# A change to a kernel

A Trainium2 kernel in Tile for eight cores. Each change is traced through the code before it is run; then its result is given, and at the end why.

## The inputs

From the reference program:

~~~python
kernel_name = 'mk_recurrent_d1_jaxref_r4_e20291'
~~~

The reference program's inputs, by name, type and shape, before any split over the cores:

~~~text
L0_attn_x: bfloat16 [4, 2048, 256]
L0_attn_W_in: bfloat16 [256, 264]
L0_attn_b_in: bfloat16 [264]
L0_attn_W_g: bfloat16 [264, 8]
L0_attn_b_g: bfloat16 [8]
L0_attn_W_out: bfloat16 [264, 256]
L0_attn_b_out: bfloat16 [256]
L0_ffn_wg: bfloat16 [32, 256]
L0_ffn_w1: bfloat16 [32, 256, 256]
L0_ffn_w2: bfloat16 [32, 256, 256]
L0_ffn_w3: bfloat16 [32, 256, 256]
L0_ffn_sw1: bfloat16 [256, 256]
L0_ffn_sw2: bfloat16 [256, 256]
L0_ffn_sw3: bfloat16 [256, 256]
~~~

## The kernel

This version passes the check below. Parts that the changes do not touch are left out, as marked.

~~~python
from concourse import mybir
import concourse.bass as bass
from concourse.libnrt import PhysicalAddress, logical_to_physical_core_id
from concourse.replica_groups import get_dma_mask_from_physical
BF = mybir.dt.bfloat16
F16 = mybir.dt.float16
F32 = mybir.dt.float32
U16 = mybir.dt.uint16
U32 = mybir.dt.uint32
I32 = mybir.dt.int32
OP = mybir.AluOpType
AF = mybir.ActivationFunctionType
AX = mybir.AxisListType
NT = 8
E = 32
NG = 4
W = 48
GS = E * W
GC = GS // 128
GP = GS + 16
NBD = 4
NC = NG * GC + 1
DB = NG * GS
CAP = 1280
XD = NG * GP
NW = NG * W
def input_shard_spec():
    return {"L0_attn_x": (("core_a", "core_b"), "hbm", None)}
def kernel(tc, ins, outs):
    nc = tc.nc
    V, S, P, T, SY = nc.vector, nc.scalar, nc.gpsimd, nc.tensor, nc.sync
# ... lines 32 to 35 left out
    with tc.tile_pool(name="c", bufs=1) as cp, \
         tc.tile_pool(name="k", bufs=3) as kp, \
         tc.tile_pool(name="ph", bufs=4, space=bass.MemoryType.PSUM) as php, \
         tc.tile_pool(name="po", bufs=2, space=bass.MemoryType.PSUM) as pop, \
         tc.tile_pool(name="pm", bufs=2, space=bass.MemoryType.PSUM) as pmp:
        def big(name):
            return php.tile([128, 512], F32, name=name, tag="big")
        def mid(name):
            return pmp.tile([128, 512], F32, name=name, tag="mid")
        def c(shape, dt, name):
            return cp.tile(shape, dt, name=name)
# ... lines 47 to 50 left out
        S.dma_start(out=wg_sb[:], in_=g("L0_ffn_wg"))
        wpc = tc.tile_pool(name="w", bufs=1)
        wp = wpc.__enter__()
        w13 = wp.tile([128, E, 2, 512], BF, name="w13")
        w2 = wp.tile([128, E, 2, 256], BF, name="w2")
        def load_experts(e0):
            for ee in range(e0, e0 + 4, 2):
                pr = slice(ee, ee + 2)
                SY.dma_start(out=w13[:, pr, :, 0:256], in_=g("L0_ffn_w1")[pr].rearrange("e (k p) h -> p (e k) h", p=128))
                SY.dma_start(out=w13[:, pr, :, 256:512], in_=g("L0_ffn_w3")[pr].rearrange("e (k p) h -> p (e k) h", p=128))
            es = slice(e0, e0 + 4)
            SY.dma_start(out=w2[:, es], in_=g("L0_ffn_w2")[es].rearrange("e (k p) h -> p (e k) h", p=128))
# ... lines 63 to 84 left out
        for e0 in range(4, E, 4):
            load_experts(e0)
        def iota(shape, pattern, dt, name, base=0, cm=0):
            t = c(shape, dt, name)
            P.iota(t[:], pattern, base=base, channel_multiplier=cm, allow_small_or_imprecise_dtypes=True)
            return t
        rp1 = tc.tile_pool(name="r1", bufs=1)
        r1 = rp1.__enter__()
        rp = tc.tile_pool(name="r", bufs=1)
        r = rp.__enter__()
        order = tc.manual_schedule(engines={mybir.EngineType.DVE, mybir.EngineType.PE, mybir.EngineType.Activation, mybir.EngineType.Pool})
        order.__enter__()
        allp = c([128, 8, 40], F32, "allp")
        alls = c([8, 8, 16], F32, "alls")
        xch = tc.collective(replica_groups=[list(range(8))], shared_outs=[allp[:], alls[:]], sems=2)
        cc = xch.__enter__()
# ... lines 101 to 107 left out
        ident16 = c([128, 128], F16, "ident16")
# ... lines 109 to 133 left out
        g1536 = iota([128, NT, 4], [[GS, NG], [0, 8]], F32, "g1536")
# ... lines 135 to 137 left out
        stx = c([33, 1024], BF, "stx")
# ... lines 139 to 141 left out
        wgf = r.tile([128, 2, 32], F32, name="wgf")
# ... lines 143 to 145 left out
        wgb = r.tile([128, 2, 32], BF, name="wgb")
# ... lines 147 to 164 left out
        sqj = kp.tile([128, 512], BF, name="sqj", tag="ash", bufs=2)
# ... lines 166 to 172 left out
        V.tensor_tensor(out=pd16[:], in0=pidx[:], in1=pm16[:], op=OP.subtract)
        sel16 = c([128, 128], F16, "sel16")
        V.tensor_scalar(sel16[:], io_m16[:].rearrange("p a b -> p (a b)"), pm16[:], None, OP.is_equal)
        ph1 = c([128, 1, 8], F16, "ph1")
# ... lines 177 to 197 left out
        P.tensor_tensor(out=nmr[:], in0=mean[:], in1=mean[:], op=OP.mult)
        P.tensor_tensor(out=ve[:], in0=ve[:], in1=nmr[:], op=OP.subtract)
        P.tensor_tensor(out=rstd[:], in0=ve[:], in1=mhalf[:], op=OP.pow)
        P.tensor_tensor(out=nmr[:], in0=mean[:], in1=rstd[:], op=OP.mult)
# ... lines 202 to 209 left out
        d4 = r.tile([128, NT, 4], F32, name="d4")
        P.tensor_tensor(out=d4[:], in0=m8[:, :, 0:4], in1=m8[:, :, 0:1].to_broadcast([128, NT, 4]), op=OP.subtract)
        P.tensor_tensor(out=d4[:], in0=d4[:], in1=rstd[:].unsqueeze(2).to_broadcast([128, NT, 4]), op=OP.mult)
        dz = lg
        P.tensor_tensor(out=dz[:], in0=lg[:], in1=m8[:, :, 0:1].to_broadcast([128, NT, E]), op=OP.subtract)
        P.tensor_tensor(out=dz[:], in0=dz[:], in1=rstd[:].unsqueeze(2).to_broadcast([128, NT, E]), op=OP.mult)
# ... lines 216 to 225 left out
        for k in range(2):
            T.transpose(pwt2[:].bitcast(BF)[0:8, 128 * k:128 * k + 128], win[:, k, 256:264], ident[:])
        S.copy(winT2[:], pwt2[:].bitcast(BF)[0:8, 0:256])
        hb0 = c([8, 1], F32, "hb0")
        P.tensor_scalar(hb0[:], bg_c[:], 0.5, None, OP.mult)
# ... lines 231 to 240 left out
        oh = r1.tile([128, NT, E, 4], BF, name="oh")
        V.tensor_tensor(out=oh[:], in0=ioek[:].unsqueeze(1).to_broadcast([128, NT, E, 4]),
                        in1=ei[:].unsqueeze(2).to_broadcast([128, NT, E, 4]), op=OP.is_equal)
        M2 = r.tile([128, NT, E, 2], BF, name="M2")
        V.tensor_tensor(out=M2[:], in0=oh[:, :, :, 0:2], in1=oh[:, :, :, 2:4], op=OP.add)
        M = r.tile([128, NT, E], BF, name="M")
        V.tensor_tensor(out=M[:], in0=M2[:, :, :, 0], in1=M2[:, :, :, 1], op=OP.add)
        M4 = M[:].rearrange("p (g t) e -> p g t e", t=2)
        pcnt = mid("pcnt")
        for t in range(2):
            T.matmul(pcnt[:, 0:NG * E], lhsT=ones[:], rhs=M4[:, :, t, :], start=(t == 0), stop=(t == 1))
        def prefix(dst, extra):
            dv = dst[:, 0:256].rearrange("p (g t e) -> p g t e", t=2, e=E)
            T.matmul(dst[:, 0:256], lhsT=tri[:], rhs=M[:].rearrange("p t e -> p (t e)"), start=True, stop=False)
            if extra:
                T.matmul(dst[:, 0:256], lhsT=ones16[:], rhs=baser[:].rearrange("p t e -> p (t e)"), start=False, stop=False)
            T.matmul(dv[:, :, 1, :], lhsT=ones[:], rhs=M4[:, :, 0, :], start=False, stop=True)
            return dv
        posv = prefix(big("pos"), False)
        pos2v = prefix(big("pos2"), True)
        bc = lambda ap: ap.unsqueeze(2).to_broadcast([128, NG, 2, E])
        cell = c([128, NG, E], F32, "cell")
        V.tensor_copy(cell[:].rearrange("p g e -> p (g e)"), pcnt[:, 0:NG * E])
        V.tensor_reduce(pay[:, 0:E], cell[:].rearrange("p g e -> p e g"), AX.X, OP.add)
        cc.remote_dma_broadcast_einops(allp[:], pay[:], remote_sem=cc.sems[0], repeat="R p f -> S p R f")
        cc.wait_inc(cc.sems[0], 16, acquire=[allp[:]])
        nb = r.tile([128, NG * E], I32, name="nb")
        s1 = r1.tile([128, NG, 2, E], F32, name="s1")
        V.tensor_scalar(nb[:], cell[:].rearrange("p g e -> p (g e)"), 31.0 - W, 0.0, OP.add, OP.max)
        V.tensor_scalar(nb[:], nb[:], 0x7E0, None, OP.bitwise_and)
        V.tensor_tensor_scan(ovp[:, 1:], onesf[:], nb[:], 0.0, OP.mult, OP.add)
        D = r.tile([128, NG, 2, E], F32, name="D")
        V.tensor_tensor(out=D[:], in0=K2[:], in1=bc(ovp[:, 0:NG * E].rearrange("p (g e) -> p g e", e=E)), op=OP.add)
        V.scalar_tensor_tensor(s1[:], posv, float(W), D[:], OP.is_ge, OP.mult)
        V.tensor_tensor(out=s1[:], in0=s1[:], in1=pos2v, op=OP.add)
        s1v = s1[:].rearrange("p g t e -> p (g t) e")
        sm = r1.tile([128, NT, E, 4], F32, name="sm", tag="sh")
        V.tensor_tensor(out=sm[:], in0=oh[:], in1=s1v.unsqueeze(3).to_broadcast([128, NT, E, 4]), op=OP.mult)
        slot = r.tile([128, NT, 4], I32, name="slot")
        with nc.allow_low_precision(reason="one nonzero term per sum, small integers"):
            V.tensor_reduce(slot[:], sm[:].rearrange("p t e k -> p t k e"), AX.X, OP.add)
        slf = slot[:].rearrange("p a b -> p (a b)")
        pci = r.tile([128, 2, 32], I32, name="pci")
        V.tensor_scalar(pci[:, 0, :], slf, 127, None, OP.bitwise_and)
        V.tensor_scalar(pci[:, 1, :], slf, 0x3F80, None, OP.bitwise_and)
        pc = r.tile([128, 2, 32], F16, name="pc")
        V.tensor_copy(pc[:], pci[:])
        Eb = r.tile([128, GC + 1, 32], F16, name="Eb")
        V.tensor_tensor(out=Eb[:], in0=ioE[:], in1=pc[:, 1, :].unsqueeze(1).to_broadcast([128, GC + 1, 32]), op=OP.is_equal)
        Rt0 = r1.tile([128, GC + 1, 32], F16, name="Rt0", tag="sh")
        Rt = r.tile([128, GC + 1, 32], F16, name="Rt")
        V.tensor_tensor(out=Rt0[:, 0:GC], in0=Eb[:, 0:GC], in1=tokl[:].rearrange("p a b c -> p (a b c)").unsqueeze(1).to_broadcast([128, GC, 32]), op=OP.mult)
        V.tensor_tensor(out=Rt0[:, GC], in0=Eb[:, GC], in1=tokb[:].rearrange("p a b -> p (a b)"), op=OP.mult)
        PP = r.tile([128, 4, 128, 8], F16, name="PP")
        for q in range(4):
            V.tensor_tensor(out=PP[:, q], in0=ioP[:], in1=pc[:, 0, 8 * q:8 * q + 8].unsqueeze(1).to_broadcast([128, 128, 8]), op=OP.is_equal)
        tab = c([128, 1024, 2], BF, "tab")
        for h in range(2):
            for k in range(2):
                pt = big("pt2")
                ptb = pt[:].bitcast(BF)
                for t in range(4):
                    T.transpose(ptb[:, 128 * t:128 * t + 128], xn[:, 4 * h + t, 128 * k:128 * k + 128], ident[:])
                S.copy(tab[:, 512 * h:512 * h + 512, k], ptb[:, 0:512])
        wc = c([128, 2, 256], BF, "wc")
        pwc = big("pwc")
        for k in range(2):
            for ck in range(2):
                T.matmul(pwc[:, 256 * k:256 * k + 256], lhsT=winT[:, ck, 128 * k:128 * k + 128], rhs=wout[:, ck, :], start=(ck == 0), stop=(ck == 1))
        S.copy(wc[:].rearrange("p a b -> p (a b)"), pwc[:])
        wgc = c([128, 2, 8], BF, "wgc")
        pgc = big("pgc")
        for k in range(2):
            for ck in range(3):
                lt = winT[:, ck, 128 * k:128 * k + 128] if ck < 2 else winT2[:, 128 * k:128 * k + 128]
                rh = wgat[:, ck, :] if ck < 2 else wgat[0:8, 2, :]
                T.matmul(pgc[:, 8 * k:8 * k + 8], lhsT=lt, rhs=rh, start=(ck == 0), stop=(ck == 2))
        S.copy(wgc[:].rearrange("p a b -> p (a b)"), pgc[:, 0:16])
        pgb = big("pgb")
        for ck in range(3):
            lt = wgat[:, ck, :] if ck < 2 else wgat[0:8, 2, :]
            rh = bin_c[:, ck:ck + 1] if ck < 2 else bin_c[0:8, 2:3]
            T.matmul(pgb[0:8, 0:1], lhsT=lt, rhs=rh, start=(ck == 0), stop=(ck == 2))
        hbg = c([8, 1], F32, "hbg")
        S.activation(hbg[:], pgb[0:8, 0:1], AF.Identity, bias=hb0[:], scale=0.5)
        pbr = big("pbr")
        for ck in range(2):
            T.matmul(pbr[0:33, 0:256], lhsT=bl[:, ck, :], rhs=wout[:, ck, :], start=(ck == 0), stop=False)
        T.matmul(pbr[0:33, 0:256], lhsT=e32[:], rhs=bout_r[:], start=False, stop=True)
        S.copy(wout2[:], pbr[0:33, 0:256])
        SY.dma_start(out=wout2[0:8, :], in_=g("L0_attn_W_out")[256:264, :])
        for h in range(2):
            SY.dma_start(out=x_sb[:, 4 * h:4 * h + 4, :], in_=x[512 * h:512 * h + 512, :].rearrange("(n p) d -> p n d", p=128))
        posS = r1.tile([128, NG, 2, E], F32, name="posS")
        S.activation(posS[:], posv, AF.Copy, scale=32768.0)
        P.memset(stx[:], 0.0)
        P.memset(stx[32:33, :], 1.0)
        gate_f = c([128, 1024], F32, "gate")
        gate = gate_f[0:8, :]
        u = c([8, 1024], BF, "u")
        for h in range(2):
            hs_ = slice(512 * h, 512 * h + 512)
            si = kp.tile([8, 512], BF, name="si", tag="ash", bufs=2)
            pg = big("pg")
            psi = big("psi")
            for k in range(2):
                T.matmul(pg[0:8, :], lhsT=wgc[:, k, :], rhs=tab[:, hs_, k], start=(k == 0), stop=(k == 1))
            for k in range(2):
                T.matmul(psi[0:8, :], lhsT=win[:, k, 256:264], rhs=tab[:, hs_, k], start=(k == 0), stop=(k == 1))
            S.activation(gate[:, hs_], pg[0:8, :], AF.Tanh, bias=hbg[:], scale=0.5)
            S.activation(u[:, hs_], gate[:, hs_], AF.Copy, bias=0.5, scale=-0.5)
            S.activation(gate[:, hs_], gate[:, hs_], AF.Copy, bias=0.5, scale=0.5)
            S.activation(si[:], psi[0:8, :], AF.Identity, bias=bsi[:])
            P.tensor_tensor(out=u[:, hs_], in0=si[:], in1=u[:, hs_], op=OP.mult)
        def lists(dst, rt):
            for q in range(32):
                gq = q // 8
                T.matmul(dst[:, gq * (GC + 1):(gq + 1) * (GC + 1)], lhsT=PP[:, gq, :, q % 8], rhs=rt[:, :, q], start=(q % 8 == 0), stop=(q % 8 == 7))
            return dst[:, 0:NG * (GC + 1)].rearrange("p (g c) -> p g c", c=GC + 1)
        pL = lists(mid("pL"), Rt0)
        T2 = r.tile([128, NC, 8], F16, name="T2")
        V.tensor_tensor(out=T2[:, 0:NC - 1, :].rearrange("p (g c) f -> p g c f", g=NG), in0=pL[:, :, 0:GC].unsqueeze(3).to_broadcast([128, NG, GC, 8]),
                        in1=ph1[:].unsqueeze(1).to_broadcast([128, NG, GC, 8]), op=OP.mult)
        ldyn = c([128, 1], F32, "ldyn")
        V.tensor_reduce(ldyn[:], pL[:, :, GC], AX.X, OP.add)
        V.tensor_scalar(T2[:, NC - 1, :], ph1[:, 0, :], ldyn[:], None, OP.mult)
        pI = mid("pI")
        T.matmul(pI[:, 0:NC * 8], lhsT=sel16[:], rhs=T2[:].rearrange("p a b -> p (a b)"), start=True, stop=True)
        idx = c([128, NC * 8 + 16], U16, "idx")
        P.memset(idx[:, NC * 8:], 0)
        V.tensor_copy(idx[:, 0:NC * 8], pI[:, 0:NC * 8])
        xe = c([128, XD + 144, 2], BF, "xe")
        tabu = tab[:].rearrange("p n k -> p (n k)").bitcast(U32).rearrange("p (n k) -> p n k", k=1)
        xeu = xe[:].rearrange("p n k -> p (n k)").bitcast(U32).rearrange("p (n k) -> p n k", k=1)
        for h in range(4):
            for gg in range(NG):
                o, n = h * GS // 4, GS // 4
                P.indirect_copy(xeu[:, gg * GP + o:gg * GP + o + n, :], tabu[:, 256 * gg:256 * gg + 256, :], idx[:, (gg * GS + o) // 16:(gg * GS + o + n) // 16], True)
        P.indirect_copy(xeu[:, XD:XD + 132, :], tabu, idx[:, DB // 16:DB // 16 + 9], True)
        xev = xe[:, 0:XD, :].rearrange("p (g n) k -> p g n k", g=NG)
        P.memset(xev[:, :, GS:, :], 0.0)
        hs = c([128, 2, 1024], BF, "hs")
        def shared_up(h):
            ts = slice(512 * h, 512 * h + 512)
            for hk in range(2):
                p1 = big("p1")
                p3 = big("p3")
                for k in range(2):
                    T.matmul(p1[:], lhsT=sw13[:, k, 128 * hk:128 * hk + 128], rhs=tab[:, ts, k], start=(k == 0), stop=(k == 1))
                for k in range(2):
                    T.matmul(p3[:], lhsT=sw13[:, k, 256 + 128 * hk:256 + 128 * hk + 128], rhs=tab[:, ts, k], start=(k == 0), stop=(k == 1))
                a = kp.tile([128, 512], BF, name="ash", bufs=2)
                S.activation(a[:], p1[:], AF.Silu)
                if h:
                    V.tensor_tensor(out=hs[:, hk, ts], in0=p3[:], in1=a[:], op=OP.mult)
                else:
                    S.copy(hs[:, hk, ts], p3[:])
                    P.tensor_tensor(out=hs[:, hk, ts], in0=hs[:, hk, ts], in1=a[:], op=OP.mult)
        shared_up(0)
        den = r.tile([128, NT], F32, name="den")
        Z = r.tile([128, NT], F32, name="Z")
        V.tensor_reduce(den[:], d4[:], AX.X, OP.add)
        V.tensor_reduce(Z[:], dz[:], AX.X, OP.add)
        V.scalar_tensor_tensor(den[:], Z[:], 1e-9, den[:], OP.mult, OP.add)
        V.reciprocal(den[:], den[:])
        w4 = r.tile([128, NT, 4], F16, name="w4")
        V.tensor_tensor(out=w4[:], in0=d4[:], in1=den[:].unsqueeze(2).to_broadcast([128, NT, 4]), op=OP.mult)
        V.tensor_tensor(out=Rt[:], in0=Eb[:], in1=w4[:].rearrange("p a b -> p (a b)").unsqueeze(1).to_broadcast([128, GC + 1, 32]), op=OP.mult)
        pW = lists(mid("pW"), Rt)
        wL = c([128, NG, GC], F16, "wL")
        V.tensor_copy(wL[:], pW[:, :, 0:GC])
        wdyn = c([128, 1], F32, "wdyn")
        V.tensor_reduce(wdyn[:], pW[:, :, GC], AX.X, OP.add)
        order.__exit__(None, None, None)
        rp.__exit__(None, None, None)
        shared_up(1)
        ltm = c([128, 8, 8], F32, "ltm")
        V.tensor_scalar(ltm[:], dlt[:], 0.0, None, OP.is_gt)
        prm = c([128, 8, 8], F32, "prm")
        V.tensor_scalar(prm[:], dlt[:], 1.0, None, OP.is_equal)
        V.tensor_tensor(out=prm[:], in0=prm[:], in1=odd[:].rearrange("p a b c -> p (a b) c"), op=OP.mult)
        msk = c([128, 2, 8], F32, "msk")
        V.tensor_copy(msk[:, 0:1, :], ltm[:, bass.ds(pid, 1), :])
        V.tensor_copy(msk[:, 1:2, :], prm[:, bass.ds(pid, 1), :])
        eo = r1.tile([1, NBD, NG * E], F32, name="eo")
        V.tensor_tensor(out=eo[:], in0=jr[:].unsqueeze(2).to_broadcast([1, NBD, NG * E]),
                        in1=ovp[0:1, 1:].unsqueeze(1).to_broadcast([1, NBD, NG * E]), op=OP.is_ge)
        ef = r1.tile([1, NBD], F32, name="ef")
        V.tensor_reduce(ef[:], eo[:], AX.X, OP.add)
        efi = r1.tile([1, NBD], I32, name="efi")
        V.tensor_scalar(efi[:], ef[:], float(NG * E - 1), None, OP.min)
        eid = c([1, NBD], I32, "eid")
        V.tensor_scalar(eid[:], efi[:], E - 1, None, OP.bitwise_and)
        sc1 = r1.tile([8, 1024], F32, name="sc1", tag="sh")
        V.tensor_tensor_scan(sc1[:], gate, u[:], 0.0, OP.mult, OP.add)
        pay2 = c([8, 16], F32, "pay2")
        V.memset(pay2[:], 0.0)
        V.tensor_copy(pay2[:, 0:1], sc1[:, 1023:1024])
        cc.remote_dma_broadcast_einops(alls[:], pay2[:], remote_sem=cc.sems[1], repeat="R p f -> S p R f")
        cc.wait_inc(cc.sems[1], 16, acquire=[alls[:]])
        xch.__exit__(None, None, None)
        ini8 = c([8, 8], F32, "ini8")
        V.tensor_tensor(out=ini8[:], in0=alls[:, :, 0], in1=msk[0:8, 1, :], op=OP.mult)
        ini = c([8, 1], F32, "ini")
        V.tensor_reduce(ini[:], ini8[:], AX.X, OP.add)
        sc2 = r1.tile([8, 1024], F32, name="sc2", tag="sh")
        for h in range(4):
            hs_ = slice(256 * h, 256 * h + 256)
            V.tensor_tensor_scan(sc2[:, hs_], gate[:, hs_], u[:, hs_], ini[:] if h == 0 else sc2[:, 256 * h - 1:256 * h], OP.mult, OP.add)
        S.copy(stx[0:8, :], sc2[:])
        pfx3 = r1.tile([128, E, 8], F32, name="pfx3")
        V.tensor_tensor(out=pfx3[:], in0=allp[:, :, 0:E].rearrange("p r e -> p e r"), in1=msk[:, 0:1, :].to_broadcast([128, E, 8]), op=OP.mult)
        pfx = c([128, E], F32, "pfx")
        V.tensor_reduce(pfx[:], pfx3[:], AX.X, OP.add)
        pfg = r1.tile([128, NG, E], F32, name="pfg")
        P.tensor_scalar(pfg[:, 0, :], pfx[:], 32768.0, -32768.0 * (CAP - 1), OP.mult, OP.add)
        P.tensor_scalar(cell[:], cell[:], 32768.0, None, OP.mult)
        for gg in range(1, NG):
            P.tensor_tensor(out=pfg[:, gg, :], in0=pfg[:, gg - 1, :], in1=cell[:, gg - 1, :], op=OP.add)
        P.tensor_tensor(out=posS[:], in0=posS[:], in1=bc(pfg[:]), op=OP.add)
        P.tensor_scalar(posS[:], posS[:], 0.0, None, OP.max)
        P.tensor_tensor(out=posS[:], in0=posS[:], in1=s1[:], op=OP.add)
        sm2 = r1.tile([128, NT, E, 4], F32, name="sm2", tag="sh")
        P.tensor_tensor(out=sm2[:], in0=oh[:], in1=posS[:].rearrange("p g t e -> p (g t) e").unsqueeze(3).to_broadcast([128, NT, E, 4]), op=OP.mult)
        gs = r1.tile([128, NT, 4], F32, name="gs")
        V.tensor_reduce(gs[:], sm2[:].rearrange("p t e k -> p t k e"), AX.X, OP.add)
        V.tensor_tensor(out=gs[:], in0=gs[:], in1=g1536[:], op=OP.subtract)
        gf = r1.tile([128, 32], F16, name="gf")
        V.tensor_scalar(gf[:], gs[:].rearrange("p a b -> p (a b)"), float(GS), None, OP.min)
        T3 = r1.tile([128, 32, 8], F16, name="T3")
        V.tensor_tensor(out=T3[:], in0=gf[:].unsqueeze(2).to_broadcast([128, 32, 8]), in1=ph1[:].to_broadcast([128, 32, 8]), op=OP.mult)
        pJ = mid("pJ")
        T.matmul(pJ[:, 0:256], lhsT=sel16[:], rhs=T3[:].rearrange("p a b -> p (a b)"), start=True, stop=True)
        gidx = c([128, 256], U16, "gidx")
        V.tensor_copy(gidx[:], pJ[:, 0:256])
        pK = mid("pK")
        for gg in range(NG):
            T.matmul(pK[0:1, 4 * gg:4 * gg + 4], lhsT=gf[:, 8 * gg + 7:8 * gg + 8], rhs=ident16[:, 124:128], start=True, stop=True)
        gl = c([1, 16], I32, "gl")
        V.tensor_copy(gl[:], pK[0:1, 0:16])
        opc = tc.tile_pool(name="o", bufs=1, reuse_waits="tile")
        o_ = opc.__enter__()
        wbc = o_.tile([128, NG, GS], F16, name="wbc")
        accx = gate_f[:].bitcast(BF).rearrange("p (t d) -> p t d", d=256)
        P.memset(gate_f[:], 0.0)
        s_sb = xT[:].rearrange("p a b -> p (a b)").rearrange("p (t d) -> p t d", d=256)
        def attn_out(t):
            ps = mid("ps")
            tsl = slice(128 * t, 128 * t + 128)
            for k in range(2):
                T.matmul(ps[:, 0:256], lhsT=tab[:, tsl, k], rhs=wc[:, k, :], start=(k == 0), stop=False)
            T.matmul(ps[:, 0:256], lhsT=stx[:, tsl], rhs=wout2[:], start=False, stop=True)
            S.copy(s_sb[:, t, :], ps[:, 0:256])
        hTd = o_.tile([128, NBD, 2, 128], BF, name="hTd")
        V.memset(hTd[:], 0.0)
        ydyn = o_.tile([128, 256], BF, name="ydyn")
        ld8 = o_.tile([128, NT], F32, name="ld8")
        V.tensor_scalar(ld8[:], t128[:], ldyn[:], -1.0, OP.subtract, OP.mult)
        def act_mul(p1, p3, n, o):
            a = kp.tile([128, 2 * NW], BF, name="a")
            S.activation(a[:, 0:n], p1[:, 0:n], AF.Silu)
            return a
        def up(e):
            p1, p3 = big("p1"), big("p3")
            for m, pp in ((0, p1), (1, p3)):
                for hk in range(2):
                    o = m * 256 + hk * 128
                    for k in range(2):
                        T.matmul(pp[:, NW * hk:NW * hk + NW], lhsT=w13[:, e, k, o:o + 128], rhs=xev[:, :, W * e:W * e + W, k], start=(k == 0), stop=(k == 1))
            hT = kp.tile([128, 2, NW], BF, name="hT")
            a = kp.tile([128, 2 * NW], BF, name="a")
            S.activation(a[:], p1[:, 0:2 * NW], AF.Silu)
            V.tensor_tensor(out=hT[:].rearrange("p a b -> p (a b)"), in0=p3[:, 0:2 * NW], in1=a[:], op=OP.mult)
            return hT
        def weights(cc):
            for gg in range(NG):
                pw = mid("pw")
                for i in range(4):
                    T.matmul(pw[:, 128 * i:128 * i + 128], lhsT=wL[:, gg, 4 * cc + i:4 * cc + i + 1].to_broadcast([128, 128]), rhs=ident16[:], start=True, stop=True)
                S.copy(wbc[:, gg, 512 * cc:512 * cc + 512], pw[:])
        def down(e, hT):
            po = pop.tile([128, 512], F32, name="po")
            for dk in range(2):
                for hk in range(2):
                    T.matmul(po[:, NW * dk:NW * dk + NW], lhsT=w2[:, e, hk, 128 * dk:128 * dk + 128], rhs=hT[:, hk, :], start=(hk == 0), stop=(hk == 1))
            y1 = o_.tile([128, NW], F32, name="y1", bufs=4)
            S.copy(y1[:], po[:, NW:2 * NW])
            for eng, dk, src in ((V, 0, po[:, 0:NW]), (P, 1, y1[:])):
                eng.tensor_tensor(out=xev[:, :, W * e:W * e + W, dk], in0=src.rearrange("p (g n) -> p g n", g=NG),
                                  in1=wbc[:, :, W * e:W * e + W], op=OP.mult)
        def dyn_up():
            p1, p3 = big("p1"), big("p3")
            regs = [T.value_load(eid[0:1, b:b + 1], min_val=0, max_val=E - 1) for b in range(NBD)]
            for b in range(NBD):
                for m, pp in ((0, p1), (1, p3)):
                    for hk in range(2):
                        o = m * 256 + hk * 128
                        for k in range(2):
                            T.matmul(pp[:, 128 * hk + 32 * b:128 * hk + 32 * b + 32], lhsT=w13[:, bass.ds(regs[b], 1), k, o:o + 128],
                                     rhs=xe[:, XD + 32 * b:XD + 32 * b + 32, k], start=(k == 0), stop=(k == 1))
            a = kp.tile([128, 2 * NW], BF, name="a")
            S.activation(a[:, 0:256], p1[:, 0:256], AF.Silu)
            for b in range(NBD):
                sl = lambda v: v.rearrange("p (h c) -> p h c", c=128)[:, :, 32 * b:32 * b + 32]
                V.tensor_tensor(out=hTd[:, b, :, 32 * b:32 * b + 32], in0=sl(p3[:, 0:256]), in1=sl(a[:, 0:256]), op=OP.mult)
            return regs
        def dyn_down(regs):
            po = pop.tile([128, 512], F32, name="po")
            for b in range(NBD):
                for hk in range(2):
                    T.matmul(po[:, 0:256], lhsT=hTd[:, b, hk, :], rhs=w2[:, bass.ds(regs[b], 1), hk, :],
                             start=(b == 0 and hk == 0), stop=(b == NBD - 1 and hk == 1))
            S.activation(ydyn[:], po[:, 0:256], AF.Copy, scale=wdyn[:])
        steps = [(up, down, e) for e in range(E)]
        steps.insert(26, (lambda e: dyn_up(), lambda e, h: dyn_down(h), None))
        prev = None
        for u_, d_, e in steps:
            if e in (0, 7, 17):
                weights((0, 7, 17).index(e))
            h = u_(e)
            if prev is not None:
                prev[0](prev[1], prev[2])
            prev = (d_, e, h)
        prev[0](prev[1], prev[2])
        for t in range(NT):
            attn_out(t)
        opc.__exit__(None, None, None)
        rp1.__exit__(None, None, None)
        wpc.__exit__(None, None, None)
        epc = tc.tile_pool(name="ev", bufs=1, reuse_waits="tile")
        ep = epc.__enter__()
        every = ep.tile([128, NT, 8, 256], BF, name="every")
        mine = ep.tile([128, NT, 256], BF, name="mine")
        G = [ep.tile([128, 1024, 2], BF, name=f"G{gg}") for gg in range(NG)]
        for t in range(NT):
            gg, t2 = divmod(t, 2)
            if t2 == 0:
                Gu = G[gg][:].rearrange("p n k -> p (n k)").bitcast(U32).rearrange("p (n k) -> p n k", k=1)
                P.indirect_copy(Gu[:, 0:1020, :], xeu[:, gg * GP:gg * GP + GS + 1, :], gidx[:, 64 * gg:64 * gg + 64], True)
                for i in range(4):
                    reg = S.value_load(gl[0:1, 4 * gg + i:4 * gg + i + 1], min_val=0, max_val=GS)
                    S.copy(G[gg][:, 1020 + i, :], xev[:, gg, bass.ds(reg, 1), :].rearrange("p a k -> p (a k)"))
            g2 = ep.tile([128, 2, 128, 2], BF, name="g2", bufs=3)
            gv = G[gg][:, 512 * t2:512 * t2 + 512, :].rearrange("p (k n) d -> p k n d", k=4)
            V.tensor_tensor(out=g2[:], in0=gv[:, 0:2], in1=gv[:, 2:4], op=OP.add)
            Ow = ep.tile([128, 128], BF, name="Ow", bufs=3)
            V.tensor_scalar(Ow[:], io128[:], ld8[:, t:t + 1], None, OP.is_equal)
            acc = pop.tile([128, 512], F32, name="acc", tag="po")
            tsl = slice(128 * t, 128 * t + 128)
            for hk in range(2):
                T.matmul(acc[:, 0:256], lhsT=hs[:, hk, tsl], rhs=sw2[:, hk, :], start=(hk == 0), stop=False)
            T.matmul(acc[:, 0:256], lhsT=ident[:], rhs=accx[:, t, :], start=False, stop=False)
            T.matmul(acc[:, 0:256], lhsT=Ow[:], rhs=ydyn[:], start=False, stop=False)
# ... lines 594 to 596 left out
            gt = kp.tile([128, 256], BF, name="gt")
            S.activation(gt[:], acc[:, 0:256], AF.Silu)
            V.tensor_tensor(out=gt[:], in0=gt[:], in1=s_sb[:, t, :], op=OP.mult)
            V.tensor_tensor(out=mine[:, t, :], in0=gt[:], in1=x_sb[:, t, :], op=OP.add)
        ov = out.rearrange("(r t p) d -> t p r d", r=8, p=128)
        NCH = 4
        TC = NT // NCH
        with tc.collective(replica_groups=[list(range(8))], shared_outs=[every[:]], sems=NCH) as cc:
            for arm in tc.SwitchCoreId([mybir.EngineType.Pool], n=128):
                rk = arm.logical % 8
                base = arm.logical - rk
                root = PhysicalAddress.from_phys(logical_to_physical_core_id(base, arm.node_id_4))
                if rk:
                    mask = get_dma_mask_from_physical(arm.pa.phys, root.phys)
                    for t in range(NT):
                        cc.remote_dma(every[:, t, rk, :], mine[:, t, :], remote_sem=cc.sems[t // TC], pid=root.pnc,
                                      routing_id=root.rid, dma_engine_mask=mask)
                else:
                    cc.wait_entry_barrier(synchronizes=[every[:]])
                    n = 0
                    for q in range(1, 8):
                        ph = logical_to_physical_core_id(base + q, arm.node_id_4)
                        n += bin(get_dma_mask_from_physical(ph, root.phys)).count("1")
                    for ch in range(NCH):
                        cc.wait_inc(cc.sems[ch], n * TC, acquire=[every[:, ch * TC:ch * TC + TC, 1:8, :]])
            pid_sp = SY.partition_id()
            with tc.If(pid_sp == 0):
                SY.dma_start(out=out[0:1024, :].rearrange("(t p) d -> p t d", p=128), in_=mine[:])
                for t in range(NT):
                    SY.dma_start(out=ov[t][:, 1:8, :], in_=every[:, t, 1:8, :])
        epc.__exit__(None, None, None)
~~~

## The check

Each version is built for the chip and then run in the instruction-level simulator with its race detector on. The run must end, and the outputs must be finite and agree with the reference within bounds. A version can fail by a data race, a semaphore race, a deadlock, NaN or inf, wrong values, a read of memory that it has not written, or a refusal by the build. The simulator fills memory that was never written with NaN and refuses most reads of bytes that still belong to an earlier tile. Tile gives a tile its slot at its first write; tiles of one tag take their slots in the order in which the code first writes them, while other ready work may be reordered; a deadlock over slots is found when the kernel is built. The race detector takes semaphore waits and drains, with what follows from them, as order. Queue order serves between TensorE's matmuls and transposes, except in the row-tile case below; on another engine it does not order a compute instruction's write after an earlier compute instruction's read, whatever the distance. It also counts as data races, when nothing orders them, two engines on one PSUM bank and 32-partition quadrant, reads included; two matmuls from different row tiles of one tiling mode into one bank and quadrant; and two Pool instructions in which different Q7 cores both read or both write the same 16 partitions, the cores being counted from each operand's start partition. A wait on an engine's compute instruction covers its earlier compute instructions. Most reads of SBUF or PSUM bytes last written under another tensor's name are refused, padding included.

## Change 1, to the kernel above

~~~diff
--- before.py
+++ after.py
@@ -302,6 +302,37 @@
                 for t in range(4):
                     T.transpose(ptb[:, 128 * t:128 * t + 128], xn[:, 4 * h + t, 128 * k:128 * k + 128], ident[:])
                 S.copy(tab[:, 512 * h:512 * h + 512, k], ptb[:, 0:512])
+        posS = r1.tile([128, NG, 2, E], F32, name="posS")
+        S.activation(posS[:], posv, AF.Copy, scale=32768.0)
+        P.memset(stx[:], 0.0)
+        P.memset(stx[32:33, :], 1.0)
+        def lists(dst, rt):
+            for q in range(32):
+                gq = q // 8
+                T.matmul(dst[:, gq * (GC + 1):(gq + 1) * (GC + 1)], lhsT=PP[:, gq, :, q % 8], rhs=rt[:, :, q], start=(q % 8 == 0), stop=(q % 8 == 7))
+            return dst[:, 0:NG * (GC + 1)].rearrange("p (g c) -> p g c", c=GC + 1)
+        pL = lists(mid("pL"), Rt0)
+        T2 = r.tile([128, NC, 8], F16, name="T2")
+        V.tensor_tensor(out=T2[:, 0:NC - 1, :].rearrange("p (g c) f -> p g c f", g=NG), in0=pL[:, :, 0:GC].unsqueeze(3).to_broadcast([128, NG, GC, 8]),
+                        in1=ph1[:].unsqueeze(1).to_broadcast([128, NG, GC, 8]), op=OP.mult)
+        ldyn = c([128, 1], F32, "ldyn")
+        V.tensor_reduce(ldyn[:], pL[:, :, GC], AX.X, OP.add)
+        V.tensor_scalar(T2[:, NC - 1, :], ph1[:, 0, :], ldyn[:], None, OP.mult)
+        pI = mid("pI")
+        T.matmul(pI[:, 0:NC * 8], lhsT=sel16[:], rhs=T2[:].rearrange("p a b -> p (a b)"), start=True, stop=True)
+        idx = c([128, NC * 8 + 16], U16, "idx")
+        P.memset(idx[:, NC * 8:], 0)
+        V.tensor_copy(idx[:, 0:NC * 8], pI[:, 0:NC * 8])
+        xe = c([128, XD + 144, 2], BF, "xe")
+        tabu = tab[:].rearrange("p n k -> p (n k)").bitcast(U32).rearrange("p (n k) -> p n k", k=1)
+        xeu = xe[:].rearrange("p n k -> p (n k)").bitcast(U32).rearrange("p (n k) -> p n k", k=1)
+        for h in range(4):
+            for gg in range(NG):
+                o, n = h * GS // 4, GS // 4
+                P.indirect_copy(xeu[:, gg * GP + o:gg * GP + o + n, :], tabu[:, 256 * gg:256 * gg + 256, :], idx[:, (gg * GS + o) // 16:(gg * GS + o + n) // 16], True)
+        P.indirect_copy(xeu[:, XD:XD + 132, :], tabu, idx[:, DB // 16:DB // 16 + 9], True)
+        xev = xe[:, 0:XD, :].rearrange("p (g n) k -> p g n k", g=NG)
+        P.memset(xev[:, :, GS:, :], 0.0)
         wc = c([128, 2, 256], BF, "wc")
         pwc = big("pwc")
         for k in range(2):
@@ -331,10 +362,6 @@
         SY.dma_start(out=wout2[0:8, :], in_=g("L0_attn_W_out")[256:264, :])
         for h in range(2):
             SY.dma_start(out=x_sb[:, 4 * h:4 * h + 4, :], in_=x[512 * h:512 * h + 512, :].rearrange("(n p) d -> p n d", p=128))
-        posS = r1.tile([128, NG, 2, E], F32, name="posS")
-        S.activation(posS[:], posv, AF.Copy, scale=32768.0)
-        P.memset(stx[:], 0.0)
-        P.memset(stx[32:33, :], 1.0)
         gate_f = c([128, 1024], F32, "gate")
         gate = gate_f[0:8, :]
         u = c([8, 1024], BF, "u")
@@ -351,34 +378,7 @@
             S.activation(u[:, hs_], gate[:, hs_], AF.Copy, bias=0.5, scale=-0.5)
             S.activation(gate[:, hs_], gate[:, hs_], AF.Copy, bias=0.5, scale=0.5)
             S.activation(si[:], psi[0:8, :], AF.Identity, bias=bsi[:])
-            P.tensor_tensor(out=u[:, hs_], in0=si[:], in1=u[:, hs_], op=OP.mult)
-        def lists(dst, rt):
-            for q in range(32):
-                gq = q // 8
-                T.matmul(dst[:, gq * (GC + 1):(gq + 1) * (GC + 1)], lhsT=PP[:, gq, :, q % 8], rhs=rt[:, :, q], start=(q % 8 == 0), stop=(q % 8 == 7))
-            return dst[:, 0:NG * (GC + 1)].rearrange("p (g c) -> p g c", c=GC + 1)
-        pL = lists(mid("pL"), Rt0)
-        T2 = r.tile([128, NC, 8], F16, name="T2")
-        V.tensor_tensor(out=T2[:, 0:NC - 1, :].rearrange("p (g c) f -> p g c f", g=NG), in0=pL[:, :, 0:GC].unsqueeze(3).to_broadcast([128, NG, GC, 8]),
-                        in1=ph1[:].unsqueeze(1).to_broadcast([128, NG, GC, 8]), op=OP.mult)
-        ldyn = c([128, 1], F32, "ldyn")
-        V.tensor_reduce(ldyn[:], pL[:, :, GC], AX.X, OP.add)
-        V.tensor_scalar(T2[:, NC - 1, :], ph1[:, 0, :], ldyn[:], None, OP.mult)
-        pI = mid("pI")
-        T.matmul(pI[:, 0:NC * 8], lhsT=sel16[:], rhs=T2[:].rearrange("p a b -> p (a b)"), start=True, stop=True)
-        idx = c([128, NC * 8 + 16], U16, "idx")
-        P.memset(idx[:, NC * 8:], 0)
-        V.tensor_copy(idx[:, 0:NC * 8], pI[:, 0:NC * 8])
-        xe = c([128, XD + 144, 2], BF, "xe")
-        tabu = tab[:].rearrange("p n k -> p (n k)").bitcast(U32).rearrange("p (n k) -> p n k", k=1)
-        xeu = xe[:].rearrange("p n k -> p (n k)").bitcast(U32).rearrange("p (n k) -> p n k", k=1)
-        for h in range(4):
-            for gg in range(NG):
-                o, n = h * GS // 4, GS // 4
-                P.indirect_copy(xeu[:, gg * GP + o:gg * GP + o + n, :], tabu[:, 256 * gg:256 * gg + 256, :], idx[:, (gg * GS + o) // 16:(gg * GS + o + n) // 16], True)
-        P.indirect_copy(xeu[:, XD:XD + 132, :], tabu, idx[:, DB // 16:DB // 16 + 9], True)
-        xev = xe[:, 0:XD, :].rearrange("p (g n) k -> p g n k", g=NG)
-        P.memset(xev[:, :, GS:, :], 0.0)
+            V.tensor_tensor(out=u[:, hs_], in0=si[:], in1=u[:, hs_], op=OP.mult)
         hs = c([128, 2, 1024], BF, "hs")
         def shared_up(h):
             ts = slice(512 * h, 512 * h + 512)
@@ -391,11 +391,7 @@
                     T.matmul(p3[:], lhsT=sw13[:, k, 256 + 128 * hk:256 + 128 * hk + 128], rhs=tab[:, ts, k], start=(k == 0), stop=(k == 1))
                 a = kp.tile([128, 512], BF, name="ash", bufs=2)
                 S.activation(a[:], p1[:], AF.Silu)
-                if h:
-                    V.tensor_tensor(out=hs[:, hk, ts], in0=p3[:], in1=a[:], op=OP.mult)
-                else:
-                    S.copy(hs[:, hk, ts], p3[:])
-                    P.tensor_tensor(out=hs[:, hk, ts], in0=hs[:, hk, ts], in1=a[:], op=OP.mult)
+                V.tensor_tensor(out=hs[:, hk, ts], in0=p3[:], in1=a[:], op=OP.mult)
         shared_up(0)
         den = r.tile([128, NT], F32, name="den")
         Z = r.tile([128, NT], F32, name="Z")
@@ -411,9 +407,15 @@
         V.tensor_copy(wL[:], pW[:, :, 0:GC])
         wdyn = c([128, 1], F32, "wdyn")
         V.tensor_reduce(wdyn[:], pW[:, :, GC], AX.X, OP.add)
-        order.__exit__(None, None, None)
-        rp.__exit__(None, None, None)
         shared_up(1)
+        sc1 = r1.tile([8, 1024], F32, name="sc1", tag="sh")
+        V.tensor_tensor_scan(sc1[:], gate, u[:], 0.0, OP.mult, OP.add)
+        pay2 = c([8, 16], F32, "pay2")
+        V.memset(pay2[:], 0.0)
+        V.tensor_copy(pay2[:, 0:1], sc1[:, 1023:1024])
+        cc.remote_dma_broadcast_einops(alls[:], pay2[:], remote_sem=cc.sems[1], repeat="R p f -> S p R f")
+        cc.wait_inc(cc.sems[1], 16, acquire=[alls[:]])
+        xch.__exit__(None, None, None)
         ltm = c([128, 8, 8], F32, "ltm")
         V.tensor_scalar(ltm[:], dlt[:], 0.0, None, OP.is_gt)
         prm = c([128, 8, 8], F32, "prm")
@@ -431,58 +433,11 @@
         V.tensor_scalar(efi[:], ef[:], float(NG * E - 1), None, OP.min)
         eid = c([1, NBD], I32, "eid")
         V.tensor_scalar(eid[:], efi[:], E - 1, None, OP.bitwise_and)
-        sc1 = r1.tile([8, 1024], F32, name="sc1", tag="sh")
-        V.tensor_tensor_scan(sc1[:], gate, u[:], 0.0, OP.mult, OP.add)
-        pay2 = c([8, 16], F32, "pay2")
-        V.memset(pay2[:], 0.0)
-        V.tensor_copy(pay2[:, 0:1], sc1[:, 1023:1024])
-        cc.remote_dma_broadcast_einops(alls[:], pay2[:], remote_sem=cc.sems[1], repeat="R p f -> S p R f")
-        cc.wait_inc(cc.sems[1], 16, acquire=[alls[:]])
-        xch.__exit__(None, None, None)
-        ini8 = c([8, 8], F32, "ini8")
-        V.tensor_tensor(out=ini8[:], in0=alls[:, :, 0], in1=msk[0:8, 1, :], op=OP.mult)
-        ini = c([8, 1], F32, "ini")
-        V.tensor_reduce(ini[:], ini8[:], AX.X, OP.add)
-        sc2 = r1.tile([8, 1024], F32, name="sc2", tag="sh")
-        for h in range(4):
-            hs_ = slice(256 * h, 256 * h + 256)
-            V.tensor_tensor_scan(sc2[:, hs_], gate[:, hs_], u[:, hs_], ini[:] if h == 0 else sc2[:, 256 * h - 1:256 * h], OP.mult, OP.add)
-        S.copy(stx[0:8, :], sc2[:])
-        pfx3 = r1.tile([128, E, 8], F32, name="pfx3")
-        V.tensor_tensor(out=pfx3[:], in0=allp[:, :, 0:E].rearrange("p r e -> p e r"), in1=msk[:, 0:1, :].to_broadcast([128, E, 8]), op=OP.mult)
-        pfx = c([128, E], F32, "pfx")
-        V.tensor_reduce(pfx[:], pfx3[:], AX.X, OP.add)
-        pfg = r1.tile([128, NG, E], F32, name="pfg")
-        P.tensor_scalar(pfg[:, 0, :], pfx[:], 32768.0, -32768.0 * (CAP - 1), OP.mult, OP.add)
-        P.tensor_scalar(cell[:], cell[:], 32768.0, None, OP.mult)
-        for gg in range(1, NG):
-            P.tensor_tensor(out=pfg[:, gg, :], in0=pfg[:, gg - 1, :], in1=cell[:, gg - 1, :], op=OP.add)
-        P.tensor_tensor(out=posS[:], in0=posS[:], in1=bc(pfg[:]), op=OP.add)
-        P.tensor_scalar(posS[:], posS[:], 0.0, None, OP.max)
-        P.tensor_tensor(out=posS[:], in0=posS[:], in1=s1[:], op=OP.add)
-        sm2 = r1.tile([128, NT, E, 4], F32, name="sm2", tag="sh")
-        P.tensor_tensor(out=sm2[:], in0=oh[:], in1=posS[:].rearrange("p g t e -> p (g t) e").unsqueeze(3).to_broadcast([128, NT, E, 4]), op=OP.mult)
-        gs = r1.tile([128, NT, 4], F32, name="gs")
-        V.tensor_reduce(gs[:], sm2[:].rearrange("p t e k -> p t k e"), AX.X, OP.add)
-        V.tensor_tensor(out=gs[:], in0=gs[:], in1=g1536[:], op=OP.subtract)
-        gf = r1.tile([128, 32], F16, name="gf")
-        V.tensor_scalar(gf[:], gs[:].rearrange("p a b -> p (a b)"), float(GS), None, OP.min)
-        T3 = r1.tile([128, 32, 8], F16, name="T3")
-        V.tensor_tensor(out=T3[:], in0=gf[:].unsqueeze(2).to_broadcast([128, 32, 8]), in1=ph1[:].to_broadcast([128, 32, 8]), op=OP.mult)
-        pJ = mid("pJ")
-        T.matmul(pJ[:, 0:256], lhsT=sel16[:], rhs=T3[:].rearrange("p a b -> p (a b)"), start=True, stop=True)
-        gidx = c([128, 256], U16, "gidx")
-        V.tensor_copy(gidx[:], pJ[:, 0:256])
-        pK = mid("pK")
-        for gg in range(NG):
-            T.matmul(pK[0:1, 4 * gg:4 * gg + 4], lhsT=gf[:, 8 * gg + 7:8 * gg + 8], rhs=ident16[:, 124:128], start=True, stop=True)
-        gl = c([1, 16], I32, "gl")
-        V.tensor_copy(gl[:], pK[0:1, 0:16])
+        rp.__exit__(None, None, None)
         opc = tc.tile_pool(name="o", bufs=1, reuse_waits="tile")
         o_ = opc.__enter__()
         wbc = o_.tile([128, NG, GS], F16, name="wbc")
         accx = gate_f[:].bitcast(BF).rearrange("p (t d) -> p t d", d=256)
-        P.memset(gate_f[:], 0.0)
         s_sb = xT[:].rearrange("p a b -> p (a b)").rearrange("p (t d) -> p t d", d=256)
         def attn_out(t):
             ps = mid("ps")
@@ -523,11 +478,15 @@
             for dk in range(2):
                 for hk in range(2):
                     T.matmul(po[:, NW * dk:NW * dk + NW], lhsT=w2[:, e, hk, 128 * dk:128 * dk + 128], rhs=hT[:, hk, :], start=(hk == 0), stop=(hk == 1))
-            y1 = o_.tile([128, NW], F32, name="y1", bufs=4)
-            S.copy(y1[:], po[:, NW:2 * NW])
-            for eng, dk, src in ((V, 0, po[:, 0:NW]), (P, 1, y1[:])):
-                eng.tensor_tensor(out=xev[:, :, W * e:W * e + W, dk], in0=src.rearrange("p (g n) -> p g n", g=NG),
-                                  in1=wbc[:, :, W * e:W * e + W], op=OP.mult)
+            ev = lambda eng, dk, src: eng.tensor_tensor(out=xev[:, :, W * e:W * e + W, dk], in0=src.rearrange("p (g n) -> p g n", g=NG),
+                                                        in1=wbc[:, :, W * e:W * e + W], op=OP.mult)
+            ev(V, 0, po[:, 0:NW])
+            if e < 8:
+                ev(V, 1, po[:, NW:2 * NW])
+            else:
+                y1 = o_.tile([128, NW], F32, name="y1", bufs=4)
+                S.copy(y1[:], po[:, NW:2 * NW])
+                ev(P, 1, y1[:])
         def dyn_up():
             p1, p3 = big("p1"), big("p3")
             regs = [T.value_load(eid[0:1, b:b + 1], min_val=0, max_val=E - 1) for b in range(NBD)]
@@ -551,19 +510,71 @@
                     T.matmul(po[:, 0:256], lhsT=hTd[:, b, hk, :], rhs=w2[:, bass.ds(regs[b], 1), hk, :],
                              start=(b == 0 and hk == 0), stop=(b == NBD - 1 and hk == 1))
             S.activation(ydyn[:], po[:, 0:256], AF.Copy, scale=wdyn[:])
+        def states():
+            ini8 = c([8, 8], F32, "ini8")
+            V.tensor_tensor(out=ini8[:], in0=alls[:, :, 0], in1=msk[0:8, 1, :], op=OP.mult)
+            ini = c([8, 1], F32, "ini")
+            V.tensor_reduce(ini[:], ini8[:], AX.X, OP.add)
+            sc2 = r1.tile([8, 1024], F32, name="sc2", tag="sh")
+            for h in range(4):
+                hs_ = slice(256 * h, 256 * h + 256)
+                V.tensor_tensor_scan(sc2[:, hs_], gate[:, hs_], u[:, hs_], ini[:] if h == 0 else sc2[:, 256 * h - 1:256 * h], OP.mult, OP.add)
+            S.copy(stx[0:8, :], sc2[:])
+            P.memset(gate_f[:], 0.0)
+        pfg = r1.tile([128, NG, E], F32, name="pfg")
+        def cidx0():
+            pfx3 = r1.tile([128, E, 8], F32, name="pfx3")
+            V.tensor_tensor(out=pfx3[:], in0=allp[:, :, 0:E].rearrange("p r e -> p e r"), in1=msk[:, 0:1, :].to_broadcast([128, E, 8]), op=OP.mult)
+            pfx = c([128, E], F32, "pfx")
+            V.tensor_reduce(pfx[:], pfx3[:], AX.X, OP.add)
+            P.tensor_scalar(pfg[:, 0, :], pfx[:], 32768.0, -32768.0 * (CAP - 1), OP.mult, OP.add)
+            P.tensor_scalar(cell[:], cell[:], 32768.0, None, OP.mult)
+            for gg in range(1, NG):
+                P.tensor_tensor(out=pfg[:, gg, :], in0=pfg[:, gg - 1, :], in1=cell[:, gg - 1, :], op=OP.add)
+        def cidx1():
+            P.tensor_tensor(out=posS[:], in0=posS[:], in1=bc(pfg[:]), op=OP.add)
+            P.tensor_scalar(posS[:], posS[:], 0.0, None, OP.max)
+            P.tensor_tensor(out=posS[:], in0=posS[:], in1=s1[:], op=OP.add)
+        def cidx2():
+            sm2 = r1.tile([128, NT, E, 4], F32, name="sm2", tag="sh")
+            P.tensor_tensor(out=sm2[:], in0=oh[:], in1=posS[:].rearrange("p g t e -> p (g t) e").unsqueeze(3).to_broadcast([128, NT, E, 4]), op=OP.mult)
+            return sm2
+        gidx = c([128, 256], U16, "gidx")
+        gl = c([1, 16], I32, "gl")
+        def cidx3(sm2):
+            gs = r1.tile([128, NT, 4], F32, name="gs")
+            V.tensor_reduce(gs[:], sm2[:].rearrange("p t e k -> p t k e"), AX.X, OP.add)
+            V.tensor_tensor(out=gs[:], in0=gs[:], in1=g1536[:], op=OP.subtract)
+            gf = r1.tile([128, 32], F16, name="gf")
+            V.tensor_scalar(gf[:], gs[:].rearrange("p a b -> p (a b)"), float(GS), None, OP.min)
+            T3 = r1.tile([128, 32, 8], F16, name="T3")
+            V.tensor_tensor(out=T3[:], in0=gf[:].unsqueeze(2).to_broadcast([128, 32, 8]), in1=ph1[:].to_broadcast([128, 32, 8]), op=OP.mult)
+            pJ = mid("pJ")
+            T.matmul(pJ[:, 0:256], lhsT=sel16[:], rhs=T3[:].rearrange("p a b -> p (a b)"), start=True, stop=True)
+            V.tensor_copy(gidx[:], pJ[:, 0:256])
+            pK = mid("pK")
+            for gg in range(NG):
+                T.matmul(pK[0:1, 4 * gg:4 * gg + 4], lhsT=gf[:, 8 * gg + 7:8 * gg + 8], rhs=ident16[:, 124:128], start=True, stop=True)
+            V.tensor_copy(gl[:], pK[0:1, 0:16])
         steps = [(up, down, e) for e in range(E)]
-        steps.insert(26, (lambda e: dyn_up(), lambda e, h: dyn_down(h), None))
+        steps.insert(20, (lambda e: dyn_up(), lambda e, h: dyn_down(h), None))
+        sm2s = []
+        extra = {5: [lambda: weights(1)], 9: [cidx0], 10: [cidx1], 12: [lambda: sm2s.append(cidx2())], 14: [lambda: cidx3(sm2s[0])],
+                 15: [lambda: weights(2)], 16: [states]}
+        for t in range(NT):
+            extra.setdefault(18 + t, []).append(lambda t=t: attn_out(t))
         prev = None
-        for u_, d_, e in steps:
-            if e in (0, 7, 17):
-                weights((0, 7, 17).index(e))
+        for i, (u_, d_, e) in enumerate(steps):
             h = u_(e)
+            if i == 0:
+                weights(0)
             if prev is not None:
                 prev[0](prev[1], prev[2])
+            for f in extra.get(i, []):
+                f()
             prev = (d_, e, h)
         prev[0](prev[1], prev[2])
-        for t in range(NT):
-            attn_out(t)
+        order.__exit__(None, None, None)
         opc.__exit__(None, None, None)
         rp1.__exit__(None, None, None)
         wpc.__exit__(None, None, None)
~~~

### Trace

1. The hunks in order.
- Hunk 1 moves `posS`, the `stx` memsets, `lists`, `pL`, `T2`, `ldyn`, `pI`, `idx`, `xe` and the `indirect_copy` calls up, to before `wc`. Tags `big` (4), `mid` (2) and `sh` (1) are touched.
- Hunks 2 and 3 remove the old copies; the `u` product moves from Pool to `V`.
- Hunk 4: in `shared_up(0)` the product goes from `S.copy` plus Pool to one `V` product out of `p3`.
- Hunk 5: `order.__exit__` and `rp.__exit__` leave their old place; `sc1`, `pay2` and the second exchange come before `ltm`.
- Hunk 6 removes the state and index code and the `gate_f` memset; `rp` closes just before `opc` opens.
- Hunk 7: `down` gives half dk=1 to `V` for `e < 8`.
- Hunk 8 adds `states`, `cidx0` to `cidx3` and the `extra` table; dyn goes from position 26 to 20; `attn_out` moves into the loop; the manual order now ends after the loop.

2. Names in hunk 1. `lists` reads `PP` and `Rt0`, both written by `V` just above. `T2` needs `ph1`, which is made earlier; `pI` needs `sel16`, also earlier. `tabu` needs all of `tab`, and the four `S.copy(tab[...])` stand before it. `idx` columns 0 to NC*8-1 come from `pI`, the last 16 from the memset. NC = 4*12+1 = 49, so NC*8 = 392; the dyn read starts at 6144//16 = 384 and takes 9 columns, 384 to 392, all written. Each moved read still has its writer before it.

3. Could the `big` slots block? `pos` is held while four `pt2` tiles pass. `pos2` is released by the `s1` add on `V`, before those. `pos` waits for the `posS` activation, which stood after nine further `big` tiles and now stands after four. The hold is shorter. Each `pt2` is freed by its own `S.copy`, an instruction earlier in the code than the next need for that slot.

4. Pool starts. `P.memset(stx[32:33, :], 1.0)` starts at partition 32, so core 0 writes there, where core 2 wrote row 32 in `P.memset(stx[:], 0.0)`. That is a true write-after-write on one tile, which Tile tracks. The next Pool instruction is now `P.memset(idx[:, NC * 8:], 0)`, in which core 2 writes partitions 32-47. Is that newly unordered? Before, the two `u` products stood between; they waited on ScalarE instructions that (as printed) wait on nothing from Pool after the `stx` memset, so they carried no wait that ordered the pair either. The bytes are of different tensors. The move removes no order here, though the Trainium skill says that consecutive Pool instructions are no barrier between cores; a small doubt stays.

5. Moved products. `u = si*u` on `V`: both inputs are in SBUF from partition 0, one quadrant, and ScalarE writes both before. `hs` with `in0=p3[:]` has one PSUM input and one SBUF input, legal on VectorE; the h=1 branch had this form. For `e < 8`, `ev(V, 1, po[:, NW:2 * NW])` likewise has one PSUM input. For `e >= 8` `S.copy` and `V` both read `po`; Tile serializes two engines on a bank within a tensor.

6. Tag `sh`, one slot. First writes now run `sm`, `Rt0`, `sc1`, `sm2` (i=12), `sc2` (i=16). `Rt0` is last read by `lists` for `pL`, before `sc1`. `sc1` is last read by the copy to `pay2`. `sm2` is last read by the `gs` reduce in `cidx3` at i=14, before `sc2` at i=16. Suspicion: `sc2` asked for before `sm2` is done? Closed by `14: [lambda: cidx3(sm2s[0])]`.

7. `rp` closes while the manual order still runs. Are `r` tiles read later? Everything after the new exit (`opc` body, `states`, `cidx*`, loop) also stood after `rp.__exit__` before, and none of it uses `r`. The `o` tiles `wbc` and `hTd` take that space; their waits fall on readers of `r` earlier in code. `pfg`, `pfx3`, `gs`, `gf` and `T3` are new first writes in `r1` with `o` open; `oh`, `s1` and `posS` were made in `r1` with `r` open above it, so the pattern is in use. No tile is added, so a space sum is not needed.

8. Exchange. `pay2` is memset then copied on `V`, then broadcast, then `cc.wait_inc(cc.sems[1], 16, ...)`. What must precede each core's send is `gate`, `u` and `sc1`, none of which depends on data after the wait. No cycle between cores. `sems[0]` and `sems[1]` stay separate. `msk` is written after the exchange and first used in `cidx0` at i=9.

9. Loop by hand.
- i=0: `up(0)`, then `weights(0)` fills `wbc` columns 0:512. i=1: `up(1)`, `down(0)` reads 0:48.
- i=5: `weights(1)` fills 512:1024. `down(10)` at i=11 reads 480:528, written.
- i=15: `weights(2)` fills 1024:1536. Expert 21 reads 1008:1056, after i=20. Good.
- i=20: `dyn_up`; i=21: `up(20)`, then `dyn_down`. `hTd` is memset before the loop, `eid` earlier, `wdyn` earlier.
- i=32: `up(31)`, `down(30)`; then the trailing call makes `down(31)`.
`attn_out(t)` runs at i=18 to 25; all eight keys are below 33.

10. `states` at i=16: scans read `gate` and `u`, `S.copy(stx[0:8, :], ...)`, then `P.memset(gate_f[:], 0.0)`. The memset is after the last scan in code, and Tile tracks that cross-engine write after read. `attn_out(0)` at i=18 reads `stx` after the copy. `accx` is read only after the loop. `s_sb` overlays `xT`; no printed line reads `xT` in the loop; its logits reads are in left-out lines before.

11. Index values. `cidx0` scales `cell` by 32768 after `nb` and `pay` have read it, and adds up `pfg`; `cidx1` adds `pfg`, clamps, adds `s1`; the same sequence as before. `gidx` and `gl` are complete at i=14 and used after the loop.

12. Could the longer manual order close a cycle? Four engines follow code order, so here a cycle needs a slot wait on a later reader or writer. `mid`: each `pw` and `ps` is freed by the next `S.copy`, `pJ` by the `gidx` copy, `pK` by the `gl` copy. `po` waits for two tiles back, already read. `hT` has 3 slots with two live; `a` and `y1` are read at once. `big`: `up` uses two, read at once. None waits forward. `T.value_load` and `bass.ds(pid, 1)` now stand inside the order; how the builder treats them there is not shown.

13. Forecast: no fault follows from the lines. The riskiest new access is the `gate_f` memset amid the loop with `sc2` sharing `sh`; the order inside `states` and `cidx3` at i=14 close it. A pass is expected.

Verdict before the run: it passes the check (chance of passing: 77 in 100).

### Result

The version passed the check.

## Why change 1 passed

A near version deadlocked:

~~~text
concourse.bass_interp.DeadlockException: Deadlock detected!
Tile sc2_1132 (needed by I-1133, InstTensorScalarPtr from kernel.py::521) is waiting for a slot of tag 'sh' of pool 'r1' (bufs=1); all of that tag's slots are held by sm2_1080.
Tile pw_1174 (needed by I-1175, InstMatmult from kernel.py::474) is waiting for a slot of tag 'mid' of pool 'pm' (bufs=2); all of that tag's slots are held by pw_1162, pw_1168.
If the tiles on a line above must be live at the same time, raise bufs= for their tag or give some of them another tag.
[cut]
~~~

From that version to this one:

~~~diff
--- before.py
+++ after.py
@@ -560,6 +560,6 @@
         steps.insert(20, (lambda e: dyn_up(), lambda e, h: dyn_down(h), None))
         sm2s = []
-        extra = {5: [lambda: weights(1)], 9: [cidx0], 10: [cidx1], 12: [lambda: sm2s.append(cidx2())], 14: [states],
-                 15: [lambda: weights(2)], 16: [lambda: cidx3(sm2s[0])]}
+        extra = {5: [lambda: weights(1)], 9: [cidx0], 10: [cidx1], 12: [lambda: sm2s.append(cidx2())], 14: [lambda: cidx3(sm2s[0])],
+                 15: [lambda: weights(2)], 16: [states]}
         for t in range(NT):
             extra.setdefault(18 + t, []).append(lambda t=t: attn_out(t))
~~~

The place that could most easily have broken is tag `sh` of pool `r1`, which has one slot shared by `sm`, `Rt0`, `sc1`, `sm2` and `sc2`, now inside code under a manual order on `V`, `P`, `T` and `S`. `sm2` is first written by `cidx2` at i=12 and last read by the first `V.tensor_reduce` in `cidx3`. With `14: [lambda: cidx3(sm2s[0])]` and `16: [states]`, that read precedes the first scan into `sc2` on the vector queue, so the slot is free when `sc2` needs it.

The near version had `states` at 14 and `cidx3` at 16. There the `sc2` scan waits for `sm2`'s slot, while the reduce that frees it stands behind that scan in the fixed vector order. The message says this: `sc2_1132` waits for tag `sh`, "held by sm2_1080".

The second line, `pw_1174` waiting on tag `mid`, likely follows from the first: `weights(2)` at i=15 needs `S.copy` to free `pw` slots, and in that version `S.copy(stx[0:8, :], sc2[:])` stands ahead of those copies on ScalarE, waiting for `sc2`.

The deciding rules are from the code (`bufs=1` order, manual schedule) and the message; the build finds the cycle.

On a chip. No chip run of this version is shown, and a pass in the simulator leaves that open.

The trace in hindsight. Step 6 decided it: it asked whether `sc2` could be asked for before `sm2` is done and closed it with the 14 and 16 entries, the very lines in which the near version differs. Step 12 covered the `mid` tiles.

Step 2 stands: 4*12+1 = 49 and 49*8 = 392 hold, and column 392, the last that the dyn read takes, is covered by the memset from `NC * 8`. Step 3 is false in one count: before the change the `posS` activation stood after eight further `big` tiles, not nine (four `pt2`, then `pwc`, `pgc`, `pgb` and `pbr`). It now stands after four, so its conclusion that the hold is shorter stands.

The pass settles step 12's doubt about `T.value_load` and `bass.ds(pid, 1)` under the manual order, and step 4's for the simulator only. Step 10 rested on left-out lines for `xT`.

To carry over. When work is moved into a fixed per-engine order, list the tiles of each single-slot tag in first-write order and check that the last read of each stands in the code before the first write of the next.
